# A change to a kernel

A Trainium2 kernel in raw Bass. Each change is traced through the code before it is run; then its result is given, and at the end why.

## The inputs

The reference program's inputs, by name, type and shape:

~~~text
x: float32 [4, 512, 256]
ctx_1024: float32 [4, 1601, 256]
L0_attn_Wq: float32 [256, 1024]
L0_attn_Wk: float32 [256, 1024]
L0_attn_Wv: float32 [256, 1024]
L0_attn_Wo: float32 [1024, 256]
L0_attn_bo: float32 [256]
L0_attn_rel_pos_bias: float32 [16, 256]
L0_xattn_Wq: float32 [256, 256]
L0_xattn_bq: float32 [256]
L0_xattn_Wkv: float32 [512, 256]
L0_xattn_bkv: float32 [512]
L0_xattn_q_gamma: float32 [16]
L0_xattn_k_gamma: float32 [16]
L0_ffn_classifier_weight: float32 [40, 256]
L0_ffn_e_score_correction_bias: float32 [40]
L0_ffn_gate_up_proj: float32 [40, 256, 256]
L0_ffn_down_proj: float32 [32, 256, 128]
~~~

## The kernel

This version passes the check below. Parts that the changes do not touch are left out, as marked.

~~~python
from contextlib import ExitStack
import concourse.bass as bass
from concourse import mybir
F32 = mybir.dt.float32
F32R = mybir.dt.float32r
I32 = mybir.dt.int32
ALU = mybir.AluOpType
ACT = mybir.ActivationFunctionType
AX = mybir.AxisListType
P = 128
B, T, D = 4, 512, 256
KD = D // P
TT = T // P
H = 16
DH = 64
PAIRS = H // 2
# ... lines 17 to 20 left out
XD = D // H
# ... lines 22 to 29 left out
        self.eng, self.sem, self.n = eng, sem, 0
    def then_wait(self, ins):
        self.n += 1
        ins.then_inc(self.sem, 1)
        self.eng.wait_ge(self.sem, self.n)
def rsqrt(dve, chain, out, x, tmp, done=None):
    chain.then_wait(dve.tensor_scalar(out.bitcast(I32), x.bitcast(I32), -0.5, float(RSQRT_MAGIC),
                                      ALU.mult, ALU.add))
    for step in range(3):
        chain.then_wait(dve.scalar_tensor_tensor(out=tmp, in0=out, scalar=-0.5, in1=out,
                                                 op0=ALU.mult, op1=ALU.mult))
        chain.then_wait(dve.tensor_tensor(tmp, tmp, x, ALU.mult))
        last = dve.scalar_tensor_tensor(out=out, in0=tmp, scalar=1.5, in1=out,
                                        op0=ALU.add, op1=ALU.mult)
# ... lines 44 to 47 left out
def layernorm(dve, chain, out, x, tiles, stats, mean_var, var, rstd, tmp, done=None):
    for t in range(tiles):
        last = dve.bn_stats(stats[:, t, :], x[:, t, :])
    chain.then_wait(last)
    for t in range(tiles):
        last = dve.bn_aggr(mean_var[:, t, :], stats[:, t, :])
# ... lines 54 to 56 left out
    for t in range(tiles):
        last = dve.tensor_scalar(out[:, t, :], x[:, t, :], mean_var[:, t, 0:1], rstd[:, t:t + 1],
                                 ALU.subtract, ALU.mult)
        if done is not None and t % TT == TT - 1:
# ... lines 61 to 111 stand in the diff
        def bank(name):
            return ctx.enter_context(nc.psum_tensor("sa_" + name, [P, 512], F32))
        sems = []
        def sem(name):
            sems.append(ctx.enter_context(nc.semaphore("sa_" + name)))
            return sems[-1]
# ... lines 118 to 122 left out
        toeplitz = sb("toeplitz", [P, H, T])
        x_sb = sb("x", [P, TT, D])
        xn = sb("xn", [P, TT, D])
# ... lines 126 to 148 stand in the diff
        w_in = [sem(f"w{n}_in") for n in "qkv"]
        bias_in = sem("bias_in")
        ext_out = sem("ext_out")
        toep_in = [sem(f"toep_in{p}") for p in range(PAIRS)]
# ... lines 153 to 160 left out
        xn_ready = sem("xn_ready")
        fill_psum = sem("fill_psum")
# ... lines 163 to 169 stand in the diff
        recip_ready = sem("recip_ready")
        probs_ready = sem("probs_ready")
        pt_psum = sem("pt_psum")
        pt_even = sem("pt_even")
        pt_odd = sem("pt_odd")
        o_psum = sem("o_psum")
        ot_ready = sem("ot_ready")
# ... lines 177 to 179 left out
        raw = [ot[:, 0:4, :], ot[:, 4:8, :], v_sb[:, 0:2, :]]
        raw = [r.rearrange("p a b -> p (a b)") for r in raw]
        def wait_out(eng, f):
            if act_out[f]:
                eng.wait_ge(fill_out_act, act_out[f])
# ... lines 185 to 192 stand in the diff
            at = pt_at(h, 0, r)
# ... lines 194 to 203 stand in the diff
                sp.dma_start(xn[:], x[0].rearrange("(t p) d -> p t d", p=P)).then_inc(xn_in, 16)
                sp.dma_start(ext[:, P:P + BIAS_LEN], bias_rev).then_inc(bias_in, 16)
                for n, (r, w) in enumerate(zip(raw, (wq, wk, wv))):
# ... lines 207 to 219 left out
                for s in range(FIRST, LAST):
                    b, i = divmod(s, STEPS)
                    if s == 0:
# ... lines 223 to 229 stand in the diff
                        sp.wait_ge(fill_out, dve_out[fill_at["y", b - 1, TT - 1]])
                        sp.dma_start(x1[b - 1].rearrange("(t p) d -> p t d", p=P), x_sb[:]
# ... lines 232 to 237 left out
            def _(pool):
                pool.memset(ident[:], 0.0).then_inc(zeroed, 1)
                pool.wait_ge(zeroed, 1)
                pool.affine_select(out=ident[:], in_=ident[:], compare_op=ALU.not_equal, fill=1.0,
# ... lines 242 to 267 stand in the diff
            @block.tensor
            def _(pe):
                def product(out, parts, chunks):
                    n = 0
                    for c in range(chunks):
                        (a_hi, a_lo), (b_hi, b_lo) = parts(c)
                        for u, v in ((a_hi, b_hi), (a_hi, b_lo), (a_lo, b_hi)):
# ... lines 275 to 284 stand in the diff
                        wait_out(pe, f - 2)
                    if kind == "xt":
# ... lines 287 to 305 left out
                    else:
# ... lines 307 to 368 stand in the diff
                    if kind == "xt":
                        act.activation(xt_hi[:, i, :], pf[f % 2][:], ACT.Copy).then_inc(fill_hi, 1)
                    elif kind == "v":
                        half, t = divmod(i, TT)
                        act.activation(v_sb[:, t, half * 512:(half + 1) * 512], pf[f % 2][:], ACT.Copy
# ... lines 374 to 418 stand in the diff
                        dve.wait_ge(x_bo_ready, b + 1)
                        dve.wait_ge(fill_psum, f + 1)
                        dve.tensor_tensor(x_sb[:, i, :], pf[f % 2][:, 0:D], x_sb[:, i, :], ALU.add
                                          ).then_inc(fill_out, 1)
                        return
                    dve.wait_ge(fill_hi, hi_out[f])
                    if kind == "xt":
# ... lines 426 to 446 stand in the diff
                                             ).then_inc(logits_ready, 1)
# ... lines 448 to 474 left out
                dve.wait_ge(bias_in, 16)
# ... lines 476 to 516 stand in the diff
def cross_attention(nc, x1, ctx_t, wq_t, bq, wkv_t, bkv, q_gamma, k_gamma, x2):
    SAFE = 40.0
    ROWS = 2 * XD
    QUADS = H // 4
    KT = -(-M_KEYS // P)
    GROUPS = [(0, 4), (4, 8), (8, 12), (12, KT)]
    KB_OF = [0, 1, 0, 2]
    SLOTS = QUADS * KT
    LAG_PV = 2
    RING = 6
    TURNED = 3
    Q_RING = 6
    SPAN = 402
    SPAN_AT = [0, 400, 800, M_KEYS - SPAN]
    PLAN = [("kv", 0), ("kv", 1), ("kv", 2), ("kv", 3), ("o", 0), ("x", 0), ("x", 1), ("kv", 4),
            ("q", 0), ("q", 1), ("kv", 5), None, ("kv", 6), ("kt", 0), ("kt", 1), ("kv", 7),
            ("kt", 2), ("o", 0), ("kv", 8), ("kt", 3), ("kv", 9), ("kv", 10), ("kv", 11), ("kv", 12),
            ("qt", 0), ("qt", 1), ("qt", 2), ("qt", 3), ("kt", 4), ("kt", 5), ("o", 0), ("kt", 6),
            ("kt", 7), ("kt", 8), ("kt", 9), ("kt", 10), ("kt", 11), ("kt", 12), ("qt", 4), ("qt", 5),
            ("qt", 6), ("qt", 7), None, ("o", 0), None, None, None, None, None, None, None, None]
    RMS_AT = [4, 16, 23, 26]
    NORM_K_AT = [7, 8, 9, 10, 19, 20, 21, 22, 26, 27, 28, 29, 30]
    SPLIT_AFTER = 3
    CUTS = -(-KT // 2)
    CUT_AT = {4: 2, 6: 3, 12: 4, 17: 5, 21: 6}
    CUT_NEXT_AT = {31: 0, 33: 1}
    SQUARE_Q_AT = 10
# ... lines 544 to 546 left out
    CUT_Q_AT = [16, 29]
    LOAD_AT = {5: 4, 7: 5, 13: 6}
    LOAD_NEXT_AT = {18: 0, 22: 1, 32: 2, 34: 3}
    LOAD_X_AT = 15
    STORE_AT = 6
    NORM_X_AT = 44
    O_AT = 4
    PRO_BANKS = [6, 7, 0, 1, 2, 3, 4, 5]
    def rows_of(c):
        return min(P, M_KEYS - c * P)
# ... lines 557 to 561 left out
    def step_of(b, s):
        step = PLAN[s]
        if step is None or step[0] == "o" and not (b >= 0 and b * SLOTS + s > KT):
            return None
        if step[0] != "o" and b + 1 >= B:
            return None
        return step
    fill_at, bank_at, left_by, holder = {}, {}, {}, {}
    act_out, dve_out, prepared, before = {}, {}, {}, {}
# ... lines 571 to 590 left out
    def fill_of(batch, kind, i):
        return fill_at[batch - 1, PLAN.index((kind, i))]
    with ExitStack() as ctx:
        def sb(name, shape, dt=F32):
            return ctx.enter_context(nc.sbuf_tensor("xa_" + name, shape, dt))
        sems = []
        def sem(name):
            sems.append(ctx.enter_context(nc.semaphore("xa_" + name)))
            return sems[-1]
# ... lines 600 to 611 left out
        xn = sb("xn", [P, TT, D])
        xt = sb("xt", [P, KD, T])
        qb = sb("qb", [P, 2, TT, D // 2])
# ... lines 615 to 621 stand in the diff
        k_aug = [sb(f"k_aug{i}", [P, QUADS, M_KEYS + 1], F32R) for i in range(2)]
        q_aug = [sb(f"q_aug{i}", [P, Q_RING, T], F32R) for i in range(2)]
        q_shift = sb("q_shift", [P, QUADS, T], F32R)
        v_one = [sb(f"v_one{i}", [P, KT, H, XD + 1]) for i in range(2)]
        probs = sb("probs", [P, RING, 2, T])
# ... lines 627 to 636 left out
        rms = [sb(f"rms{i}", [P, 4 * H]) for i in range(4)]
        rms_q = sb("rms_q", [P, TT * H])
        rms_tmp = [sb(f"rms_tmp{i}", [P, 4 * H]) for i in range(2)]
        q_hi = xt[:].rearrange("p c t -> p (c t)").rearrange("p (t d) -> p t d", t=TT).bitcast(F32R)
        q_heads = qb[:].rearrange("p a t (h d) -> p (a t h) d", d=XD)
        wkv_raw = x_sb[:].rearrange("p t d -> p (t d)").rearrange("p (c n) -> p c n", c=KD)
        banks = ctx.enter_context(nc.psum_tensor("xa_banks", [P, 8, 512], F32))
        wkv_in = sem("wkv_in")
        w_in = sem("w_in")
        ctx_in = [sem("ctx_in0"), sem("ctx_in1")]
# ... lines 647 to 653 left out
        ct0_hi_done = sem("ct0_hi_done")
        ct_ready = sem("ct_ready")
        xn_ready = sem("xn_ready")
        prep_psum = sem("prep_psum")
        prep_out = sem("prep_out")
        prep_out_act = sem("prep_out_act")
# ... lines 660 to 665 stand in the diff
        q_tok_ready = sem("q_tok_ready")
# ... lines 667 to 672 left out
        s_psum = sem("s_psum")
        probs_ready = sem("probs_ready")
        pv_done = sem("pv_done")
        o_ready = sem("o_ready")
        x_bv_ready = sem("x_bv_ready")
# ... lines 678 to 683 stand in the diff
            if act_out[f]:
                eng.wait_ge(prep_out_act, act_out[f])
            if dve_out[f]:
                eng.wait_ge(prep_out, dve_out[f])
        with nc.Block() as block:
# ... lines 689 to 731 left out
            def _(pool):
                chain = Chain(pool, pool_chain)
                def cut(batch, g):
                    i, n, count = (CUTS * batch + g) % 2, cut_size(g), CUTS * batch + g
                    pool.wait_ge(ctx_in[i], 16 * (count // 2 + 1))
                    before_b, before_g = divmod(count - 2, CUTS)
                    pool.wait_ge(prep_psum, fill_of(before_b, "kv", min(2 * before_g + 1, KT - 1)) + 1)
                    chain.then_wait(pool.tensor_copy(ct_hi[i][:, :, 0:n], raw[i][:, :, 0:n]))
                    pool.tensor_tensor(ct_lo[i][:, :, 0:n], raw[i][:, :, 0:n],
                                       ct_hi[i][:, :, 0:n].bitcast(F32), ALU.subtract
                                       ).then_inc(ct_ready, 1)
# ... lines 743 to 759 stand in the diff
                    if c >= TURNED:
                        pool.wait_ge(prep_psum, fill_of(batch, "kt", c - TURNED) + 1)
                    elif batch >= 1:
                        pool.wait_ge(prep_psum, fill_of(batch - 1, "kt", KT + c - TURNED) + 1)
# ... lines 764 to 793 left out
                for b in range(-1, B + 1):
                    nb = b + 1
                    for s in slots_of(b):
# ... lines 797 to 805 left out
                        if 0 <= b < B and s == STORE_AT:
                            pool.wait_ge(x_in, 16 * (b + 1))
                            pool.tensor_tensor(x_sb[:], x_sb[:],
                                               bkv_row[:, D:2 * D].unsqueeze(1).to_broadcast([P, TT, D]),
# ... lines 810 to 819 stand in the diff
                            cut(nb, CUT_AT[s])
                        if s == SQUARE_Q_AT:
                            wait_out(pool, fill_of(nb, "q", 1))
                            pool.tensor_tensor(xn[:].rearrange("p t (h d) -> p (t h) d", d=XD),
# ... lines 824 to 831 stand in the diff
                    m, count, i = rows_of(c), CUTS * batch + c // 2, c % 2
                    pe.wait_ge(ct_ready, count + 1)
# ... lines 834 to 919 left out
                def times_v(j):
                    b, g, c, m = quad(j)
                    group = j // KT
                    pe.wait_ge(probs_ready, 2 * j + 2)
                    if c == 0:
                        if group >= 2:
                            pe.wait_ge(o_ready, group - 1)
                        if left_by[group] is not None:
                            wait_out(pe, left_by[group])
                    for i in range(4):
                        last = pe.matmul(banks[32 * i:32 * i + XD + 1, 6 + group % 2, :],
                                         v_one[b % 2][0:m, c, 4 * g + i, :],
                                         probs[0:m, (2 * j + i // 2) % RING, i % 2, :],
                                         start=(c == 0), stop=(c == KT - 1))
                    last.then_inc(pv_done, 1)
# ... lines 935 to 983 left out
            def _(act):
# ... lines 985 to 989 left out
                def evacuate(b, s):
# ... lines 991 to 996 left out
                    if kind == "kt":
                        m = rows_of(i)
                        act.activation(k_aug[nb % 2][:, :, i * P:i * P + m],
                                       banks[:, bank_at[f], :].rearrange("p (g k) -> p g k", g=QUADS)
                                       [:, :, 0:m], ACT.Copy).then_inc(prep_out_act, 1)
                    elif kind == "x":
                        act.activation(xt[:, i, :], banks[:, bank_at[f], :], ACT.Copy
                                       ).then_inc(prep_out_act, 1)
# ... lines 1005 to 1012 stand in the diff
                            if n >= RING:
                                act.wait_ge(pv_done, (n - RING) // 2 + 1)
                            act.activation(probs[0:m, n % RING, :, :],
# ... lines 1016 to 1019 left out
            def _(dve):
# ... lines 1021 to 1031 left out
                def rms_part(part, squares, total, out, tmp, done):
                    if part == 0:
                        chain.then_wait(dve.tensor_reduce(total, squares, AX.X, ALU.add))
                        chain.then_wait(dve.tensor_scalar(total, total, 1.0 / XD, RMS_EPS,
                                                          ALU.mult, ALU.add))
                    elif part == 1:
                        chain.then_wait(dve.tensor_scalar(out.bitcast(I32), total.bitcast(I32), -0.5,
                                                          float(RSQRT_MAGIC), ALU.mult, ALU.add))
                        newton(out, total, tmp)
                    else:
                        newton(out, total, tmp)
                        newton(out, total, tmp, done)
                def rms_k(batch, g, part):
                    lo, hi = GROUPS[g]
                    m, n = rows_of(lo), (hi - lo) * H
                    if part == 0:
# ... lines 1048 to 1054 stand in the diff
                    step = step_of(b, s)
                    if step is None or step[0] in ("kt", "qt") or b < 0 and step[0] == "x":
                        return
                    kind, i = step
# ... lines 1059 to 1104 left out
                def shift(b):
# ... lines 1106 to 1112 left out
                    for t in range(TT):
                        dve.memset(k_tok[t % 2][:].bitcast(F32), 0.0).then_inc(shift_zeroed, 1)
                        dve.wait_ge(shift_zeroed, TT * b + t + 1)
                        dve.tensor_reduce(k_tok[t % 2][:, :, 0:1], maxima[:, :, t, :], AX.X, ALU.max,
                                          negate=True).then_inc(shift_tok_ready, 1)
                        dve.wait_ge(shift_psum, TT * b + t + 1)
# ... lines 1119 to 1124 stand in the diff
                for g in range(2):
                    dve.wait_ge(ct0_hi_done, g + 1)
# ... lines 1127 to 1139 left out
                for b in range(-1, B + 1):
                    nb = b + 1
                    if 0 <= b < B:
                        with dve.If(risk > 0):
                            shift(b)
                        with dve.Else():
# ... lines 1146 to 1151 stand in the diff
                            dve.wait_ge(pv_done, j + 1)
# ... lines 1153 to 1175 left out
def experts(nc, x2, cls_t, score_bias, gate_up_t, down_t, out):
# ... lines 1177 to 1181 left out
    with ExitStack() as ctx:
        def sb(name, shape, dt=F32):
            return ctx.enter_context(nc.sbuf_tensor("mo_" + name, shape, dt))
        sems = []
        def sem(name):
            sems.append(ctx.enter_context(nc.semaphore("mo_" + name)))
            return sems[-1]
        ident = sb("ident", [P, P])
        acc = sb("acc", [P, TILES, D])
        xn = sb("xn", [P, TILES, D])
# ... lines 1192 to 1202 left out
        scores = sb("scores", [P, TILES, E_ALL])
# ... lines 1204 to 1234 left out
        exp_ready = sem("exp_ready")
# ... lines 1236 to 1280 left out
                def low(done, i):
                    pool.wait_ge(w_hi_ready, done + 1)
                    pool.tensor_tensor(gu_lo[i][:], gu_raw[i][:], gu_hi[i][:].bitcast(F32), ALU.subtract)
                    pool.tensor_tensor(dn_lo[i][:], dn_raw[i][:], dn_hi[i][:].bitcast(F32), ALU.subtract
                                       ).then_inc(w_ready, 1)
# ... lines 1286 to 1377 left out
                def cut(turn, i):
                    act.wait_ge(gu_in[i], turn * 32 + 32)
                    act.activation(gu_hi[i][:], gu_raw[i][:], ACT.Copy)
                    act.activation(dn_hi[i][:], dn_raw[i][:], ACT.Copy).then_inc(w_hi_ready, 1)
# ... lines 1382 to 1527 left out
~~~

## The check

Each version is built for the chip and then run in the instruction-level simulator with its race detector on. The run must end, and the outputs must be finite and agree with the reference within bounds. A version can fail by a data race, a semaphore race, a deadlock, NaN or inf, wrong values, a read of memory that it has not written, or a refusal by the build. The simulator fills memory that was never written with NaN and refuses most reads of bytes that still belong to an earlier tile.

## Change 1, to the kernel above

~~~diff
--- before.py
+++ after.py
@@ -61,51 +61,39 @@
             last.then_inc(done, 1)
     return last
 def self_attention(nc, x, wq, wk, wv, wo, bo, bias_rev, ext_scratch, x1):
-    STEPS = H * TT
-    PER_PAIR = 2 * TT
-    LAG_T = 3
-    LAG_PV = LAG_T + 2
+    STEPS = PAIRS * TT
+    LAG_T = 2
+    LAG_PV = 4
     SLOTS = 6
-    TURNED = 3
+    SCORES = 3
+    OUTS = PAIRS + 2
     BIAS_W = T + P
-    NORM_X_AT = 36
-    Y_AT = [10, 11, 13, 15]
-    LOAD_X_AT = 16
-    LOAD_XN_AT = 54
-    FIRST = 52 - STEPS
-    LAST = STEPS * B + Y_AT[-1] + 2
+    NORM_X_AT = 12
+    LOAD_X_AT = 15
+    ADD_BO_AT = 20
+    LOAD_XN_AT = 27
+    FIRST = 26 - STEPS
+    LAST = STEPS * B + 15
     PT_K = (TT - 1) * P
     PT_W = (TT - 1) * (PT_K + P) + P
-    def fill_here(s):
+    FILLS = {26: [("xt", 1, 0), ("xt", 1, 1)], 28: [("q", 1, 0)], 29: [("k", 1, 0)],
+             30: [("v", 1, 0)], 31: [("v", 1, 1)], 2: [("v", 0, 2)], 3: [("v", 0, 3)],
+             15: [("v", 0, 4)], 18: [("v", 0, 5)], 19: [("v", 0, 6)], 22: [("v", 0, 7)],
+             6: [("y", -1, 0)], 10: [("y", -1, 1)], 11: [("y", -1, 2)], 14: [("y", -1, 3)]}
+    for p in range(PAIRS - 1):
+        FILLS[TT * p], FILLS[TT * p + 1] = [("q", 0, p + 1)], [("k", 0, p + 1)]
+    def fills_of(s):
         b, i = divmod(s, STEPS)
-        if i in Y_AT and 1 <= b <= B:
-            return "y", b - 1, Y_AT.index(i)
-        if i in (52, 53) and b + 1 < B:
-            return "xt", b + 1, i - 52
-        if i in (56, 58) and b + 1 < B:
-            return "qk"[i // 58], b + 1, 0
-        if i in (57, 59, 61, 63) and b + 1 < B:
-            return "v", b + 1, (i - 57) // 2
-        if not 0 <= b < B:
-            return None
-        if i in (12, 14, 17, 19):
-            return "v", b, TT + (12, 14, 17, 19).index(i)
-        if i == 9 or i % PER_PAIR == 2 and i != 10 and i < 56:
-            return "k", b, i // PER_PAIR + 1
-        if i % PER_PAIR == 0 and i < 56:
-            return "q", b, i // PER_PAIR + 1
-        return None
+        return [(kind, b + ahead, n) for kind, ahead, n in FILLS.get(i, ()) if 0 <= b + ahead < B]
     fill_at, what = {}, []
     hi_out, act_out, dve_out = [], [], []
     for s in range(FIRST, LAST):
-        fill = fill_here(s)
-        if fill is None:
-            continue
-        fill_at[fill] = len(what)
-        what.append(fill)
-        hi_out.append(sum(f[0] in ("xt", "q", "k") for f in what))
-        act_out.append(sum(f[0] == "v" for f in what))
-        dve_out.append(sum(f[0] != "v" for f in what))
+        for fill in fills_of(s):
+            fill_at[fill] = len(what)
+            what.append(fill)
+            hi_out.append(sum(f[0] in ("xt", "q", "k") for f in what))
+            act_out.append(sum(f[0] == "v" for f in what))
+            dve_out.append(sum(f[0] != "v" for f in what))
     with ExitStack() as ctx:
         def sb(name, shape, dt=F32):
             return ctx.enter_context(nc.sbuf_tensor("sa_" + name, shape, dt))
@@ -126,23 +114,24 @@
         xt_hi = sb("xt_hi", [P, KD, T], F32R)
         xt_lo = sb("xt_lo", [P, KD, T], F32R)
         v_sb = sb("v", [P, TT, HD])
-        q_two = [sb(f"q{i}", [P, 2, T], F32R) for i in range(2)]
-        k_hi = [sb(f"k_hi{i}", [P, 2, T], F32R) for i in range(2)]
-        k_lo = [sb(f"k_lo{i}", [P, 2, T], F32R) for i in range(2)]
+        q_hi = [sb(f"q_hi{i}", [P, T], F32R) for i in range(2)]
+        q_lo = [sb(f"q_lo{i}", [P, T], F32R) for i in range(2)]
+        k_hi = [sb(f"k_hi{i}", [P, T], F32R) for i in range(2)]
+        k_lo = [sb(f"k_lo{i}", [P, T], F32R) for i in range(2)]
         probs = sb("probs", [P, SLOTS, T])
         pt = sb("pt", [P, 4 * PT_W + TT * P])
-        ot = sb("ot", [P, PAIRS, T])
+        ot = sb("ot", [P, OUTS, T])
         stats = sb("stats", [P, TT, 6])
         mean_var = sb("mean_var", [P, TT, 2])
         var = sb("var", [P, TT])
         rstd = sb("rstd", [P, TT])
         tmp = sb("tmp", [P, TT])
-        neg_max = sb("neg_max", [P, STEPS])
-        sums = sb("sums", [P, STEPS])
-        recip = sb("recip", [P, STEPS])
+        neg_max = sb("neg_max", [P, 2 * STEPS])
+        sums = sb("sums", [P, 2 * STEPS])
+        recip = sb("recip", [P, 2 * STEPS])
         pf = [bank(f"pf{i}") for i in range(2)]
-        ps = [bank(f"ps{i}") for i in range(2)]
-        ptr = [bank(f"ptr{i}") for i in range(TURNED)]
+        ps = [bank(f"ps{i}") for i in range(SCORES)]
+        ptr = [bank(f"ptr{i}") for i in range(2)]
         po = bank("po")
         xn_in = sem("xn_in")
         x_in = sem("x_in")
@@ -163,7 +152,6 @@
         fill_hi = sem("fill_hi")
         fill_out = sem("fill_out")
         fill_out_act = sem("fill_out_act")
-        k_both = sem("k_both")
         s_psum = sem("s_psum")
         logits_ready = sem("logits_ready")
         exp_ready = sem("exp_ready")
@@ -185,8 +173,9 @@
             if dve_out[f]:
                 eng.wait_ge(fill_out, dve_out[f])
         def tile_of(t):
-            h, r = divmod(t % STEPS, TT)
-            return h, r, (r + 1) * P
+            pair, rest = divmod(t, 2 * TT)
+            r, a = divmod(rest, 2)
+            return 2 * (pair % PAIRS) + a, r, (r + 1) * P
         def pt_at(h, k, r):
             return (h % 4) * PT_W + k * PT_K + r * P
         def pt_blocks(h, r):
@@ -194,10 +183,10 @@
             return pt[:, at:at + (r + 1) * PT_K].rearrange("p (k c) -> p k c", c=PT_K)[:, :, 0:P]
         def turned(t):
             h, r, w = tile_of(t)
-            return ptr[t % TURNED][:, 0:w].rearrange("p (k c) -> p k c", c=P)
+            return ptr[t % 2][:, 0:w].rearrange("p (k c) -> p k c", c=P)
         def value_step(s):
-            pair, k = divmod(s - LAG_PV - (PER_PAIR - 1), PER_PAIR)
-            return (pair, k) if 0 <= pair < PAIRS * B and k < TT else None
+            pair, at = divmod(s - LAG_PV - (TT - 1), TT)
+            return (pair, at) if 0 <= pair < PAIRS * B and at in (0, 2) else None
         with nc.Block() as block:
             @block.sync
             def _(sp):
@@ -223,7 +212,7 @@
                         for p in range(1, PAIRS):
                             load_toeplitz(p)
                         sp.dma_start(wo_sb[:], wo.rearrange("(c p) n -> p c n", p=P)).then_inc(wo_in, 16)
-                    if i == LOAD_XN_AT and b + 2 < B + 1 and b + 1 < B - 1:
+                    if i == LOAD_XN_AT and b + 2 < B:
                         sp.wait_ge(fill_psum, fill_at["xt", b + 1, KD - 1] + 1)
                         sp.dma_start(xn[:], x[b + 2].rearrange("(t p) d -> p t d", p=P)).then_inc(xn_in, 16)
                     if i == LOAD_X_AT and b >= 1:
@@ -242,26 +231,15 @@
                                    base=0, pattern=[[-1, P]], channel_multiplier=1
                                    ).then_inc(ident_ready, 1)
                 pool.wait_ge(bo_in, 16)
-                for s in range(FIRST, STEPS * B):
+                for s in range(STEPS * B):
                     b, i = divmod(s, STEPS)
-                    fill = fill_here(s)
-                    if fill is not None and fill[0] == "k":
-                        pair = PAIRS * fill[1] + fill[2]
-                        pool.wait_ge(fill_hi, hi_out[fill_at[fill]])
-                        if s > 0:
-                            pool.wait_ge(probs_ready, s)
-                        for a in range(2):
-                            here, there = slice(DH * a, DH * (a + 1)), slice(DH * (1 - a), DH * (2 - a))
-                            pool.tensor_copy(k_hi[pair % 2][there, a, :],
-                                             k_hi[pair % 2][here, a, :].bitcast(F32)).then_inc(k_both, 1)
-                            pool.wait_ge(k_both, 2 * pair + a + 1)
-                    if s < 0:
-                        continue
-                    h, r, w = tile_of(s)
-                    pool.wait_ge(recip_ready, s + 1)
-                    pool.tensor_scalar(probs[:, s % SLOTS, 0:w], probs[:, s % SLOTS, 0:w],
-                                       recip[:, i:i + 1], None, ALU.mult).then_inc(probs_ready, 1)
-                    if i == LOAD_X_AT + 8:
+                    for t in (2 * s, 2 * s + 1):
+                        h, r, w = tile_of(t)
+                        col = t % (2 * STEPS)
+                        pool.wait_ge(recip_ready, s + 1)
+                        pool.tensor_scalar(probs[:, t % SLOTS, 0:w], probs[:, t % SLOTS, 0:w],
+                                           recip[:, col:col + 1], None, ALU.mult).then_inc(probs_ready, 1)
+                    if i == ADD_BO_AT:
                         pool.wait_ge(x_in, 16 * (b + 1))
                         pool.tensor_tensor(x_sb[:], x_sb[:], bo_row[:].unsqueeze(1)
                                            .to_broadcast([P, TT, D]), ALU.add).then_inc(x_bo_ready, 1)
@@ -275,10 +253,7 @@
                             last = pe.matmul(out, u, v, start=(n == 0), stop=(n == 3 * chunks - 1))
                             n += 1
                     return last
-                def fill(s):
-                    this = fill_here(s)
-                    if this is None:
-                        return
+                def fill(this):
                     kind, b, i = this
                     f = fill_at[this]
                     if f >= 2:
@@ -307,62 +282,68 @@
                         pe.wait_ge(ot_ready, PAIRS * (b + 1))
                         pe.wait_ge(wo_in, 16)
                         for p in range(PAIRS):
-                            last = pe.matmul(pf[f % 2][:, 0:D], ot[:, p, i * P:(i + 1) * P],
+                            last = pe.matmul(pf[f % 2][:, 0:D],
+                                             ot[:, (PAIRS * b + p) % OUTS, i * P:(i + 1) * P],
                                              wo_sb[:, p, :], start=(p == 0), stop=(p == PAIRS - 1))
                     last.then_inc(fill_psum, 1)
-                def scores(t):
-                    h, r, w = tile_of(t)
-                    pair, a = t // PER_PAIR, h % 2
-                    if t % PER_PAIR == 0:
+                def scores(s):
+                    h, r, w = tile_of(2 * s)
+                    pair = s // TT
+                    if r == 0:
                         pe.wait_ge(fill_out, dve_out[fill_at["k", pair // PAIRS, pair % PAIRS]])
-                        pe.wait_ge(k_both, 2 * (pair + 1))
-                    if t >= 2:
-                        pe.wait_ge(logits_ready, t - 1)
-                    for n, k in enumerate((k_hi, k_lo)):
-                        last = pe.matmul(ps[t % 2][:, 0:w], q_two[pair % 2][:, a, r * P:(r + 1) * P],
-                                         k[pair % 2][:, a, 0:w], start=(n == 0), stop=(n == 1))
-                    last.then_inc(s_psum, 1)
+                    if s >= 1:
+                        pe.wait_ge(logits_ready, 2 * s - 1)
+                    q = slice(r * P, (r + 1) * P)
+                    for n, (u, v) in enumerate(((q_hi, k_hi), (q_hi, k_lo), (q_lo, k_hi))):
+                        for a in range(2):
+                            rows = slice(a * DH, (a + 1) * DH)
+                            last = pe.matmul(ps[(2 * s + a) % SCORES][:, 0:w], u[pair % 2][rows, q],
+                                             v[pair % 2][rows, 0:w], start=(n == 0), stop=(n == 2))
+                            if n == 2:
+                                last.then_inc(s_psum, 1)
                 def turn(t):
                     h, r, w = tile_of(t)
                     pe.wait_ge(probs_ready, t + 1)
-                    if t >= TURNED:
-                        pe.wait_ge((pt_even, pt_odd)[(t - TURNED) % 2], (t - TURNED) // 2 + 1)
+                    if t >= 2:
+                        pe.wait_ge((pt_even, pt_odd)[t % 2], t // 2)
                     for k in range(r + 1):
-                        last = pe.transpose(ptr[t % TURNED][:, k * P:(k + 1) * P],
+                        last = pe.transpose(ptr[t % 2][:, k * P:(k + 1) * P],
                                             probs[:, t % SLOTS, k * P:(k + 1) * P], ident[:])
                     last.then_inc(pt_psum, 1)
-                def times_v(pair, k):
+                def times_v(pair, first):
                     b, p = divmod(pair, PAIRS)
-                    if k == 0:
+                    if first == 0:
                         pe.wait_ge(pt_even, TT * (pair + 1))
                         pe.wait_ge(pt_odd, TT * (pair + 1))
-                        wait_out(pe, fill_at["v", b, TT * (p // 4) + TT - 1])
                         if pair >= 1:
                             pe.wait_ge(ot_ready, pair)
-                    for a in range(2):
-                        h = 2 * p + a
-                        last = pe.matmul(po[a * DH:(a + 1) * DH, k * P:T],
-                                         v_sb[:, k, h * DH:(h + 1) * DH],
-                                         pt[:, pt_at(h, k, k):pt_at(h, k, TT)],
-                                         start=(k == 0), stop=(k == TT - 1))
-                    if k == TT - 1:
+                    wait_out(pe, fill_at["v", b, TT * (p // 4) + first + 1])
+                    for k in (first, first + 1):
+                        for a in range(2):
+                            h = 2 * p + a
+                            last = pe.matmul(po[a * DH:(a + 1) * DH, k * P:T],
+                                             v_sb[:, k, h * DH:(h + 1) * DH],
+                                             pt[:, pt_at(h, k, k):pt_at(h, k, TT)],
+                                             start=(k == 0), stop=(k == TT - 1))
+                    if first == 2:
                         last.then_inc(o_psum, 1)
                 pe.wait_ge(ident_ready, 1)
                 for s in range(FIRST, LAST):
                     if 0 <= s < STEPS * B:
                         scores(s)
-                    fill(s)
+                    for this in fills_of(s):
+                        fill(this)
                     if 0 <= s - LAG_T < STEPS * B:
-                        turn(s - LAG_T)
+                        turn(2 * (s - LAG_T))
+                        turn(2 * (s - LAG_T) + 1)
                     if value_step(s) is not None:
                         times_v(*value_step(s))
             @block.scalar
             def _(act):
-                def high(s):
-                    this = fill_here(s)
-                    if this is None or this[0] == "y":
+                def high(this):
+                    kind, b, i = this
+                    if kind == "y":
                         return
-                    kind, b, i = this
                     f = fill_at[this]
                     pair = PAIRS * b + i
                     act.wait_ge(fill_psum, f + 1)
@@ -374,45 +355,43 @@
                                        ).then_inc(fill_out_act, 1)
                     else:
                         if pair >= 2:
-                            act.wait_ge(s_psum, PER_PAIR * (pair - 1))
-                        for a in range(2):
-                            rows = slice(a * DH, (a + 1) * DH)
-                            last = act.activation((q_two, k_hi)[kind == "k"][pair % 2][rows, a, :],
-                                                  pf[f % 2][rows, :], ACT.Copy)
-                        last.then_inc(fill_hi, 1)
+                            act.wait_ge(s_psum, 2 * TT * (pair - 1))
+                        act.activation((q_hi, k_hi)[kind == "k"][pair % 2][:], pf[f % 2][:], ACT.Copy
+                                       ).then_inc(fill_hi, 1)
                 def exps(t):
                     h, r, w = tile_of(t)
-                    i = t % STEPS
+                    i = t % (2 * STEPS)
                     act.wait_ge(logits_ready, t + 1)
                     act.activation(probs[:, t % SLOTS, 0:w], probs[:, t % SLOTS, 0:w], ACT.Exp,
                                    bias=neg_max[:, i:i + 1], scale=-1.0,
                                    accum_out=sums[:, i:i + 1]).then_inc(exp_ready, 1)
                 for n, (r, hi) in enumerate(zip(raw, w_hi)):
                     if n == 1:
-                        high(FIRST)
-                        high(FIRST + 1)
+                        for this in fills_of(FIRST):
+                            high(this)
                     act.wait_ge(w_in[n], 16)
                     act.activation(hi[:].rearrange("p c n -> p (c n)"), r, ACT.Copy
                                    ).then_inc(w_hi_done, 1)
-                for s in range(FIRST + 2, LAST):
+                for s in range(FIRST + 1, LAST):
                     if 0 <= s < STEPS * B:
-                        exps(s)
-                    high(s)
-                    t = s - LAG_T
-                    if 0 <= t < STEPS * B and t % 2 == 1:
+                        exps(2 * s)
+                        exps(2 * s + 1)
+                    for this in fills_of(s):
+                        high(this)
+                    if 0 <= s - LAG_T < STEPS * B:
+                        t = 2 * (s - LAG_T) + 1
                         h, r, w = tile_of(t)
                         act.wait_ge(pt_psum, t + 1)
-                        if t // PER_PAIR >= 2:
-                            act.wait_ge(o_psum, t // PER_PAIR - 1)
+                        if t // (2 * TT) >= 2:
+                            act.wait_ge(o_psum, t // (2 * TT) - 1)
                         act.activation(pt_blocks(h, r), turned(t), ACT.Copy).then_inc(pt_odd, 1)
             @block.vector
             def _(dve):
                 chain = Chain(dve, dve_chain)
-                def low(s):
-                    this = fill_here(s)
-                    if this is None or this[0] == "v":
+                def low(this):
+                    kind, b, i = this
+                    if kind == "v":
                         return
-                    kind, b, i = this
                     f = fill_at[this]
                     pair = PAIRS * b + i
                     if kind == "y":
@@ -426,21 +405,18 @@
                         dve.tensor_tensor(xt_lo[:, i, :], pf[f % 2][:], xt_hi[:, i, :].bitcast(F32),
                                           ALU.subtract).then_inc(fill_out, 1)
                         return
-                    for a in range(2):
-                        rows, others = slice(a * DH, (a + 1) * DH), slice((1 - a) * DH, (2 - a) * DH)
-                        hi = (q_two, k_hi)[kind == "k"][pair % 2][rows, a, :]
-                        lo = q_two[pair % 2][others, a, :] if kind == "q" else k_lo[pair % 2][rows, a, :]
-                        last = dve.tensor_tensor(lo, pf[f % 2][rows, :], hi.bitcast(F32), ALU.subtract)
-                    last.then_inc(fill_out, 1)
+                    hi, lo = ((q_hi, q_lo), (k_hi, k_lo))[kind == "k"]
+                    dve.tensor_tensor(lo[pair % 2][:], pf[f % 2][:], hi[pair % 2][:].bitcast(F32),
+                                      ALU.subtract).then_inc(fill_out, 1)
                 def biased(t):
                     h, r, w = tile_of(t)
-                    i = t % STEPS
-                    if t < STEPS and t % PER_PAIR == 0:
-                        dve.wait_ge(toep_in[t // PER_PAIR], 16)
+                    i = t % (2 * STEPS)
+                    if t < 2 * STEPS and t % (2 * TT) == 0:
+                        dve.wait_ge(toep_in[t // (2 * TT)], 16)
                     if t >= SLOTS:
                         dve.wait_ge(pt_psum, t - SLOTS + 1)
                     dve.wait_ge(s_psum, t + 1)
-                    dve.tensor_tensor_reduce(out=probs[:, t % SLOTS, 0:w], in0=ps[t % 2][:, 0:w],
+                    dve.tensor_tensor_reduce(out=probs[:, t % SLOTS, 0:w], in0=ps[t % SCORES][:, 0:w],
                                              in1=toeplitz[:, h, w - 1::-1], scale=-1.0 / DH,
                                              scalar=3.0e38, op0=ALU.add, op1=ALU.min,
                                              accum_out=neg_max[:, i:i + 1]
@@ -476,41 +452,40 @@
                 dve.tensor_copy(ext[:, P + BIAS_LEN:],
                                 ext[:, P + BIAS_LEN - 1:P + BIAS_LEN].to_broadcast([H, BIAS_LEN])
                                 ).then_inc(ext_done, 1)
-                for i in range(2):
-                    for a in range(2):
-                        dve.memset(k_lo[i][(1 - a) * DH:(2 - a) * DH, a, :].bitcast(F32), 0.0)
                 for n in range(2 * TT + 4):
                     norm_x(0, n)
                 for n, (r, hi, lo) in enumerate(zip(raw, w_hi, w_lo)):
                     if n == 1:
-                        low(FIRST)
-                        low(FIRST + 1)
+                        for this in fills_of(FIRST):
+                            low(this)
                     dve.wait_ge(w_hi_done, n + 1)
                     dve.tensor_tensor(lo[:].rearrange("p c n -> p (c n)"), r,
                                       hi[:].rearrange("p c n -> p (c n)").bitcast(F32),
                                       ALU.subtract).then_inc(w_ready, 1)
-                for s in range(FIRST + 2, LAST):
+                for s in range(FIRST + 1, LAST):
                     b, i = divmod(s, STEPS)
                     if 0 <= s < STEPS * B:
-                        biased(s)
-                    if 0 <= s - 1 < STEPS * B:
-                        dve.wait_ge(exp_ready, s)
-                        dve.reciprocal(recip[:, (s - 1) % STEPS:(s - 1) % STEPS + 1],
-                                       sums[:, (s - 1) % STEPS:(s - 1) % STEPS + 1]).then_inc(recip_ready, 1)
-                    low(s)
-                    t = s - LAG_T
-                    if 0 <= t < STEPS * B and t % 2 == 0:
+                        biased(2 * s)
+                        biased(2 * s + 1)
+                    if 0 <= s - LAG_T < STEPS * B:
+                        t = 2 * (s - LAG_T)
                         h, r, w = tile_of(t)
                         dve.wait_ge(pt_psum, t + 1)
-                        if t // PER_PAIR >= 2:
-                            dve.wait_ge(o_psum, t // PER_PAIR - 1)
+                        if t // (2 * TT) >= 2:
+                            dve.wait_ge(o_psum, t // (2 * TT) - 1)
                         dve.tensor_copy(pt_blocks(h, r), turned(t)).then_inc(pt_even, 1)
-                    if value_step(s) is not None and value_step(s)[1] == TT - 1:
+                    if 0 <= s < STEPS * B:
+                        dve.wait_ge(exp_ready, 2 * s + 2)
+                        dve.reciprocal(recip[:, 2 * i:2 * i + 2], sums[:, 2 * i:2 * i + 2]
+                                       ).then_inc(recip_ready, 1)
+                    for this in fills_of(s):
+                        low(this)
+                    if value_step(s) is not None and value_step(s)[1] == 2:
                         pair = value_step(s)[0]
-                        if pair % PAIRS == 0 and pair >= PAIRS:
-                            dve.wait_ge(fill_psum, fill_at["y", pair // PAIRS - 1, TT - 1] + 1)
+                        if pair >= OUTS:
+                            dve.wait_ge(fill_psum, fill_at["y", (pair - OUTS) // PAIRS, TT - 1] + 1)
                         dve.wait_ge(o_psum, pair + 1)
-                        dve.tensor_copy(ot[:, pair % PAIRS, :], po[:]).then_inc(ot_ready, 1)
+                        dve.tensor_copy(ot[:, pair % OUTS, :], po[:]).then_inc(ot_ready, 1)
                     if 0 <= b < B - 1 and 0 <= i - NORM_X_AT < 2 * TT + 4:
                         norm_x(b + 1, i - NORM_X_AT)
         nc.all_engine_barrier(sems_to_clear=range(sems[0].num, sems[-1].num + 1))
@@ -615,7 +590,7 @@
         q_lo = sb("q_lo", [P, TT, D], F32R)
         k_tok = [sb(f"k_tok{i}", [P, H, ROWS], F32R) for i in range(TURNED)]
         kb = [sb(f"kb{i}", [P, n, D]) for i, n in enumerate((4, 4, 1))]
-        sq = sb("sq", [P, 4, D])
+        sq = sb("sq", [P, 5, D])
         raw = [sb(f"raw{i}", [P, KD, 2 * P]) for i in range(2)]
         ct_hi = [sb(f"ct_hi{i}", [P, KD, 2 * P], F32R) for i in range(2)]
         ct_lo = [sb(f"ct_lo{i}", [P, KD, 2 * P], F32R) for i in range(2)]
@@ -660,6 +635,9 @@
         k_out = sem("k_out")
         sq_ready = sem("sq_ready")
         rms_ready = sem("rms_ready")
+        kn_ready = sem("kn_ready")
+        k0_hi_done = sem("k0_hi_done")
+        q0_hi_done = sem("q0_hi_done")
         k_tok_ready = sem("k_tok_ready")
         q_sq_ready = sem("q_sq_ready")
         q_ready = sem("q_ready")
@@ -678,6 +656,8 @@
         x2_part = sem("x2_part")
         dve_chain = sem("dve_chain")
         pool_chain = sem("pool_chain")
+        def sq_at(c):
+            return 4 if c == KT - 1 else c % 4
         def cut_size(g):
             return min(M_KEYS - 2 * g * P, 2 * P)
         def wait_out(eng, f):
@@ -743,17 +723,17 @@
                 def square_k(batch, c):
                     m, g, i = rows_of(c), c // 4, c % 4
                     pool.wait_ge(k_out, batch * KT + c + 1)
-                    if i == 0 and batch * 4 + g >= 1:
+                    if i == 0 and c < KT - 1 and batch * 4 + g >= 1:
                         pool.wait_ge(rms_ready, batch * 4 + g)
-                    pool.tensor_tensor(sq[0:m, i, :], kb[KB_OF[g]][0:m, i, :], kb[KB_OF[g]][0:m, i, :],
+                    pool.tensor_tensor(sq[0:m, sq_at(c), :], kb[KB_OF[g]][0:m, i, :], kb[KB_OF[g]][0:m, i, :],
                                        ALU.mult).then_inc(sq_ready, 1)
                 def norm_k(batch, c):
                     m, g, i = rows_of(c), c // 4, c % 4
                     pool.wait_ge(rms_ready, batch * 4 + g + 1)
                     heads = kb[KB_OF[g]][0:m, i, :].rearrange("p (h d) -> p h d", h=H)
-                    chain.then_wait(pool.tensor_tensor(
-                        heads, heads, rms[g][0:m, i * H:(i + 1) * H].unsqueeze(2)
-                        .to_broadcast([m, H, XD]), ALU.mult))
+                    pool.tensor_tensor(heads, heads, rms[g][0:m, i * H:(i + 1) * H].unsqueeze(2)
+                                       .to_broadcast([m, H, XD]), ALU.mult).then_inc(kn_ready, 1)
+                    pool.wait_ge(kn_ready, batch * KT + c + 1)
                 def split_k(batch, c):
                     m, g, i = rows_of(c), c // 4, c % 4
                     slot = (batch * KT + c) % TURNED
@@ -810,10 +790,14 @@
                                                ALU.add).then_inc(x_bv_ready, 1)
                         if nb >= B:
                             continue
-                        if step is not None and step[0] == "kv":
+                        if nb >= 1 and step is not None and step[0] == "kv":
                             square_k(nb, step[1])
                         if s in NORM_K_AT:
                             norm_k(nb, NORM_K_AT.index(s))
+                        if s in CUT_NEXT_AT and nb + 1 < B:
+                            cut(nb + 1, CUT_NEXT_AT[s])
+                        if nb == 0:
+                            continue
                         if s + SPLIT_AFTER < SLOTS and (PLAN[s + SPLIT_AFTER] or ("", 0))[0] == "kt":
                             split_k(nb, PLAN[s + SPLIT_AFTER][1])
                         if s in CUT_AT:
@@ -824,8 +808,6 @@
                                                q_heads, q_heads, ALU.mult).then_inc(q_sq_ready, 1)
                         if s in CUT_Q_AT:
                             cut_q(nb, CUT_Q_AT.index(s))
-                        if s in CUT_NEXT_AT and nb + 1 < B:
-                            cut(nb + 1, CUT_NEXT_AT[s])
             @block.tensor
             def _(pe):
                 def keys_values(batch, c, bank):
@@ -1005,8 +987,49 @@
                     else:
                         act.activation(q_aug[i % 2][:, (4 * nb + i // 2) % Q_RING, :],
                                        banks[:, bank_at[f], :], ACT.Copy).then_inc(prep_out_act, 1)
+                def high_first(s):
+                    step = step_of(-1, s)
+                    if step is not None and step[0] == "kv":
+                        c = step[1]
+                        m, g, i = rows_of(c), c // 4, c % 4
+                        act.wait_ge(k_out, c + 1)
+                        if i == 0 and 1 <= g < 3:
+                            act.wait_ge(rms_ready, g)
+                        act.activation(sq[0:m, sq_at(c), :], kb[KB_OF[g]][0:m, i, :], ACT.Square
+                                       ).then_inc(sq_ready, 1)
+                    if s + SPLIT_AFTER < SLOTS and (PLAN[s + SPLIT_AFTER] or ("", 0))[0] == "kt":
+                        c = PLAN[s + SPLIT_AFTER][1]
+                        m, g, i = rows_of(c), c // 4, c % 4
+                        act.wait_ge(kn_ready, c + 1)
+                        if c >= TURNED:
+                            act.wait_ge(prep_psum, fill_of(0, "kt", c - TURNED) + 1)
+                        act.activation(k_tok[c % TURNED][0:m, :, 0:XD],
+                                       kb[KB_OF[g]][0:m, i, :].rearrange("p (h d) -> p h d", h=H), ACT.Copy
+                                       ).then_inc(k0_hi_done, 1)
+                    if s in CUT_AT:
+                        g = CUT_AT[s]
+                        n = cut_size(g)
+                        act.wait_ge(ctx_in[g % 2], 16 * (g // 2 + 1))
+                        act.wait_ge(prep_psum, fill_of(0, "kv", 2 * g - 3) + 1)
+                        act.activation(ct_hi[g % 2][:, :, 0:n], raw[g % 2][:, :, 0:n], ACT.Copy
+                                       ).then_inc(ct0_hi_done, 1)
+                    if s == SQUARE_Q_AT:
+                        wait_out(act, fill_of(0, "q", 1))
+                        act.activation(xn[:].rearrange("p t (h d) -> p (t h) d", d=XD), q_heads, ACT.Square
+                                       ).then_inc(q_sq_ready, 1)
+                    if s in CUT_Q_AT:
+                        half, n = CUT_Q_AT.index(s), TT * H // 2
+                        if half == 0:
+                            act.wait_ge(q_ready, 1)
+                        else:
+                            act.wait_ge(prep_psum, fill_of(0, "qt", 3) + 1)
+                        act.activation(q_hi.rearrange("p t (h a d) -> p (t h) a d", a=2, d=XD),
+                                       q_heads[:, half * n:(half + 1) * n, :].unsqueeze(2)
+                                       .to_broadcast([P, n, 2, XD]), ACT.Copy).then_inc(q0_hi_done, 1)
                 for b in range(-1, B):
                     for s in slots_of(b):
+                        if b < 0:
+                            high_first(s)
                         for n in range(2 * (b * SLOTS + s), 2 * (b * SLOTS + s) + 2) if b >= 0 else ():
                             _, _, _, m = quad(n // 2)
                             act.wait_ge(s_psum, n + 1)
@@ -1048,7 +1071,7 @@
                         dve.wait_ge(sq_ready, batch * KT + hi)
                     if part == 1 and batch >= 1:
                         dve.wait_ge(k_tok_ready, (batch - 1) * KT + hi)
-                    rms_part(part, sq[0:m, 0:hi - lo, :].rearrange("p t (h d) -> p (t h) d", h=H),
+                    rms_part(part, sq[0:m, sq_at(lo):sq_at(lo) + hi - lo, :].rearrange("p t (h d) -> p (t h) d", h=H),
                              square_sum[0][0:m, 0:n], rms[g][0:m, 0:n], rms_tmp[0][0:m, 0:n],
                              rms_ready)
                 def evacuate(b, s):
@@ -1119,6 +1142,30 @@
                         dve.tensor_copy(q_shift[:, :, t * P:(t + 1) * P],
                                         banks[:, 4 + t % 2, :].rearrange("p (g k) -> p g k", g=QUADS)
                                         ).then_inc(shift_ready, 1)
+                def low_first(s):
+                    if s + SPLIT_AFTER < SLOTS and (PLAN[s + SPLIT_AFTER] or ("", 0))[0] == "kt":
+                        c = PLAN[s + SPLIT_AFTER][1]
+                        m, g, i = rows_of(c), c // 4, c % 4
+                        dve.wait_ge(k0_hi_done, c + 1)
+                        dve.tensor_tensor(k_tok[c % TURNED][0:m, :, XD:ROWS],
+                                          kb[KB_OF[g]][0:m, i, :].rearrange("p (h d) -> p h d", h=H),
+                                          k_tok[c % TURNED][0:m, :, 0:XD].bitcast(F32), ALU.subtract
+                                          ).then_inc(k_tok_ready, 1)
+                    if s in CUT_AT:
+                        g = CUT_AT[s]
+                        n = cut_size(g)
+                        dve.wait_ge(ct0_hi_done, g + 1)
+                        dve.tensor_tensor(ct_lo[g % 2][:, :, 0:n], raw[g % 2][:, :, 0:n],
+                                          ct_hi[g % 2][:, :, 0:n].bitcast(F32), ALU.subtract
+                                          ).then_inc(ct_ready, 1)
+                    if s in CUT_Q_AT:
+                        half, n = CUT_Q_AT.index(s), TT * H // 2
+                        dve.wait_ge(q0_hi_done, half + 1)
+                        hi, lo = (q.rearrange("p t (h a d) -> p (t h) a d", a=2, d=XD)
+                                  for q in (q_hi, q_lo[:]))
+                        dve.tensor_tensor(lo, q_heads[:, half * n:(half + 1) * n, :].unsqueeze(2)
+                                          .to_broadcast([P, n, 2, XD]), hi.bitcast(F32), ALU.subtract
+                                          ).then_inc(q_tok_ready, 1)
                 dve.wait_ge(wkv_hi_done, 1)
                 dve.tensor_tensor(wkv_lo[:], wkv_raw, wkv_hi[:].bitcast(F32), ALU.subtract
                                   ).then_inc(wkv_ready, 1)
@@ -1146,6 +1193,8 @@
                             dve.nop()
                     for s in slots_of(b):
                         evacuate(b, s)
+                        if b < 0:
+                            low_first(s)
                         j = b * SLOTS + s - LAG_PV
                         if j >= 0 and j % KT == KT - 1:
                             group = j // KT
~~~

### Trace

1. Hunks in order.
 - Self constants: STEPS = 32, LAG_T 2, LAG_PV 4, OUTS 10, LOAD_X_AT 15, FIRST = -6, LAST = 128 + 15 = 143. The FILLS table may give two fills in one step.
 - Buffers: q_hi, q_lo, k_hi, k_lo of [P, T]; ot with 10 slots; ps 3 banks, ptr 2 banks; k_both gone.
 - tile_of, turned, value_step: the two heads of a pair alternate.
 - sync: the xn load condition; LOAD_X_AT changes the x1 store step. pool: no k copies, two tiles a step.
 - tensor: three products over two 64-row halves; turn in pairs; times_v in halves; y reads ot modulo 10.
 - scalar and vector: the same schedule, one reciprocal over two columns.
 - cross_attention: sq has 5 slots; kn_ready, k0_hi_done, q0_hi_done are new; batch 0 squares and splits move to high_first and low_first; the pool skips them at nb == 0.

2. Space. PSUM in self attention is pf 2 + ps 3 + ptr 2 + po 1 = 8 banks. In SBUF k_hi and k_lo shrink by 8 KiB together, q is equal, ot grows 4 KiB, and sq grows 1 KiB in the other function. Growth is small.

3. Score banks. `pe.wait_ge(logits_ready, 2 * s - 1)` at s = 1 waits for 1: tile 2 takes bank 2, tile 3 takes bank 0, whose user tile 0 is read. At s = 50, tiles 100 and 101 reuse the banks of 97 and 98, and 99 logits are required. The two row halves run from partitions 0 and 64. Could two row tiles write one bank at once? (2s)%3 and (2s+1)%3 always differ, and the next user waits for the DVE read. The `start=(n == 0)` clear is per bank, so neither half clears the other. Closed.

4. probs and ptr. biased(2s+1) waits for pt_psum >= 2s-4, meaning tile 2s-5 turned. That tile is turned at PE step s-1. Turning it needs pool step s-3 and recip_ready s-2, which DVE iteration s-3 gives. No cycle. turn(2) waits pt_even >= 1 and turn(3) waits pt_odd >= 1; turn(255) waits pt_odd >= 127, which is tile 253. Right.

5. q and k. The fill for pair p+1 is at step 4p; ACT waits `s_psum >= 2 * TT * (pair - 1)` = 8p, which covers every tile of pair p-1, the last user of that slot. DVE writes lo after fill_hi, so it is behind the same wait. scores at r == 0 waits the k fill's dve_out, which counts the q low too. Old lines involving k_both are not needed, since each head's q and k share partitions.

6. values. value_step(7) = (0, 0), value_step(9) = (0, 2). v fills 0 to 3 come at -2, -1, 2, 3, and 4 to 7 at 15, 18, 19, 22; pair 4 starts at 23. The waits `first + 1` cover k = first and first + 1. Does the next batch's v write overtake reads? Half 0 is rewritten from i = 30, after pair 3's reads at 21; half 1 from i = 15, after pair 7's at i = 5. ACT waits for the later fill_psum, and the Trainium skill on PSUM says MATMULs complete in program order, so this closes.

7. ot. Pair 10 overwrites slot 0 at step 49 after `fill_at["y", 0, 3]`, at step 46. Pair 18 overwrites slot 8 (pair 8, batch 1) after y of batch 1. Pairs 8 and 9 use fresh slots, though slots 0 to 7 held raw weights; the DVE's reads of those increment `w_ready`, which PE waits for ahead of `o_psum`, and the DVE waits for `o_psum` before it writes ot. Ordered.

8. x_sb and the store. The sync loop is `for s in range(FIRST, LAST)`, and the store sits under `if i == LOAD_X_AT and b >= 1`, writing `x1[b - 1]`. Trips with i = 15: s = 15 has b = 0 and no store; s = 47 stores x1[0]; s = 79 stores x1[1]; s = 111 stores x1[2]; x1[3] needs s = 143. LAST is 143, so the last trip is s = 142, i = 14. Is that trip reached? No. In the old constants LAST = 256 + 17 = 273 and the store step was 272, so it was inside. The last y fill, at i = 14, is s = 142 and does run, so x_sb gets the result and it never leaves SBUF.

9. Could another line store batch 3? Lines 232 to 237 and other sync lines are left out. The old loop already stored x1[3] at s = 272, so a second store would be redundant; none is printed. An omitted end wait on the store's semaphore would hang instead, but none is visible. cross_attention takes x1 as input for all B = 4 batches, so x1[3] is read from DRAM nobody wrote.

10. Cross attention, ct. ACT waits `fill_of(0, "kv", 2 * g - 3)`: g = 2 gives kv 1, g = 6 gives kv 9, equal to the pool's old bound. ct_ready increments come from DVE for g up to 6, then pool at s = 31. Could pool's increment stand in for g = 6? The pool first does norm_k(0, 12), which needs rms_ready 4, which needs kv 12, which needs ct_ready 7. Ordered.

11. sq and k_tok. Chunk 12 uses slot 4, rms_k reads sq_at(12) = 4 for one slot, and groups 0 to 2 read 0 to 3. ACT's `1 <= g < 3` waits rms_ready g before reusing slots 0 to 3. k_tok hi waits kn_ready c+1 and prep_psum of kt c-3; the DVE low follows k0_hi_done. Closed.

12. Weighing. The pipeline rewrite holds in the places traced. The certain fault is the loop bound: x1[3] is never stored, on every schedule. The forecast is that cross attention's load of x1[3] meets never-written DRAM, filled with NaN; it may be reported as NaN, but the fault is the unwritten read.

Verdict before the run: it reads memory that it has not written, or goes out of bounds (chance of passing: 4 in 100).

### Result

The version deadlocked.

~~~text
DeadlockException: Deadlock detected!
simulate(): machine quiescent with 5 timeline(s) still parked — deadlock:
  The program has branches, so an instruction said to be still to come may never run.
  Core 0: SP is stuck at I-7360 (UnconditionalBranch, just after kernel.py:224): sa_x1_out (Sem117) is 48 and must be >= 64. Everything found on this core that adds to it has run; SP I-86 (DMACopy, kernel.py:220) is the last in program order.
  Core 0: PE is stuck at I-7368 (EventSemaphore, just after kernel.py:285): barrier_Pool_Activation_PE_DVE_SP_release (Sem97) is 0 and must be >= 1. PL I-7375 (EventSemaphore, just before kernel.py:491) would add 4, but comes 1 instruction after I-7374, where PL is stuck; 4 more instructions would add to it.
  Core 0: ACT is stuck at I-7366 (EventSemaphore, just after kernel.py:387): barrier_Pool_Activation_PE_DVE_SP_release (Sem97) is 0 and must be >= 1. PL I-7375 (EventSemaphore, just before kernel.py:491) would add 4, but comes 1 instruction after I-7374, where PL is stuck; 4 more instructions would add to it.
  Core 0: PL is stuck at I-7374 (EventSemaphore, just after kernel.py:240): barrier_Pool_Activation_PE_DVE_SP_gather (Sem96) is 3 and must be >= 4. SP I-7371 (Drain, just after kernel.py:224) would add 1, but comes 1 instruction after I-7360, where SP is stuck; 16 more instructions would add to it.
  ... the rest is left out
~~~

## Trying a fix

Step 8 found this fault. `sa_x1_out` stands at 48, three stores of 16, and SP waits for 64: the fourth is the x1[3] store at s = 143, outside `LAST`. Step 9 rightly said that an omitted end wait would hang. The other parked engines wait at the barrier.

~~~diff
--- before.py
+++ after.py
@@ -74,5 +74,5 @@
     LOAD_XN_AT = 27
     FIRST = 26 - STEPS
-    LAST = STEPS * B + 15
+    LAST = STEPS * B + LOAD_X_AT + 1
     PT_K = (TT - 1) * P
     PT_W = (TT - 1) * (PT_K + P) + P
~~~

`LAST` becomes 144, so trip 143 issues the fourth store and `sa_x1_out` can reach 64. That trip adds no fill, turn, value step or norm, since each is guarded by B, and no buffer grows. The engines had already run self attention through to its barrier. Cross attention, which the hang hid, remains the risk; its printed batch 0 handovers between ACT, DVE and Pool recount as ordered, but many of its waits are left out. Chance of passing: 82 in 100.

The patched version passed the check.

The run confirms the bound: with the trip at s = 143 the fourth store is issued, and the check passes, though the patched version was not run on a chip. The patch cures the fault, with no added wait and no part of the change given up. Cross attention, the risk that the forecast named, passed in the same run; no hunk of it was tested alone. One sentence before the run was too wide: SP had not reached the barrier of self attention, since its drain, which would add the fourth gather count, came after the wait where it was stuck.

## Why change 1 failed

The rule comes from the code and the message: a wait for a count that the issued increments cannot reach never ends. Before the change, `LAST = STEPS * B + Y_AT[-1] + 2` ended one past the store's step, because `Y_AT[-1]` was 15 and `LOAD_X_AT` was 16. A chip would be harmed too, since the Trainium skill on debugging hangs lists unsatisfiable semaphore waits as a cause. That was not run.

The trace in hindsight. Step 8 found the missing store with correct numbers. Step 9 weighed the right consequence, "An omitted end wait on the store's semaphore would hang instead, but none is visible", and then set it aside. It took an unprinted wait for an absent one and sent the run on into `cross_attention`.

The printed code pointed the other way. `self_attention` ends in `nc.all_engine_barrier(sems_to_clear=...)` over the semaphores in its list. The increment of the last store has to be waited for before that clear, or it would race with it. A passing kernel with B = 4 stores therefore very likely has SP wait for all four before the barrier. A missing store then stops SP first, and the read of unwritten x1[3] in step 12 is never reached.

The pass of the patched version, which differs only in the loop end, bears out step 8's arithmetic.

To carry over. When a software pipeline's step constants change, check that the exclusive loop end exceeds the last step of every engine's periodic action, stores included. If one is missed, compare the increments issued with the final wait before following the data downstream, and expect such a wait before a barrier that clears semaphores.
